# Layer-normed graph neural network with five GRU steps and residual add

A Trainium2 kernel in raw Bass, and a series of changes to it. Each change is traced through the code, then its result is given.

The kernel sorts the edges into 25 chunks of 512 target nodes, packs them into groups of 512 edges, and keeps the node states as scaled fp16 high and low halves in `hrows`, which holds two alternating copies. Seven layer-norm groups fill the first copy. In each of five steps the gpsimd queue gathers rows into `G`, the vector engine builds one-hot blocks in `OH`, and the tensor engine sums them per chunk in `ps_agg` and computes the GRU gates in `ps_r`, `ps_z`, `ps_in` and `ps_hn`. The scalar engine applies the activations and stores new rows through `rowbuf`; a final pass adds the state to `x`. Counting semaphores order the engines and their transfers, with `q` numbering the 125 chunk updates.

## The reference

~~~python
import numpy as np
import jax
import jax.numpy as jnp
def _softmax(x, axis=-1):
    return jax.nn.softmax(x, axis=axis)
def _gelu(x):
    return jax.nn.gelu(x, approximate=True)
def _silu(x):
    return jax.nn.silu(x)
def _sigmoid(x):
    return jax.nn.sigmoid(x)
def _layernorm(x, axis=-1, eps=1e-05):
    m = jnp.mean(x, axis=axis, keepdims=True)
    v = jnp.var(x, axis=axis, keepdims=True)
    return (x - m) / jnp.sqrt(v + eps)
def _scatter_add(tgt, idx, src, axis=0):
    return tgt.at[idx].add(src)
def _segment_sum(src, seg, n):
    return jax.ops.segment_sum(src, seg, n)
kernel_name = 'mk_gnn_preln_d1_gnn_r8_1a0c58'
def setup_inputs(seed: int=0):
    np.random.seed(seed)
    _w = jnp.asarray
    def _rec_inputs():
        import jax
        import jax.numpy as jnp
        _gk = jax.random.key(seed)
        x = -0.0003713 + 1 * jax.random.normal(jax.random.fold_in(_gk, 1), (12500, 128), jnp.float32)
        _s = jax.random.randint(jax.random.fold_in(_gk, 2), (100000,), 0, 12500, jnp.int32)
        _d = jax.random.randint(jax.random.fold_in(_gk, 3), (100000,), 0, 12500, jnp.int32)
        _loop = jnp.arange(12500, dtype=jnp.int32)
        src = jnp.concatenate([_s, _d, _loop])
        dst = jnp.concatenate([_d, _s, _loop])
        _o = jnp.argsort(dst, stable=True)
        src = src[_o]
        dst = dst[_o]
        return (x, src, dst)
    x, src, dst = _rec_inputs()
    def _L0_gnn_setup():
        import jax, jax.numpy as jnp
        import numpy as np
        N_NODES = 12500
        N_EDGES = 75000
        H = 128
        NUM_STEPS = 5
        key = jax.random.key(seed)
        ks = jax.random.split(key, 8)
        s = 0.05
        return {'x': jax.random.normal(ks[0], (N_NODES, H), dtype=jnp.float32), 'edge_index': jax.random.randint(ks[1], (2, N_EDGES), 0, N_NODES, dtype=jnp.int64), 'W_msg': jax.random.normal(ks[2], (H, H), dtype=jnp.float32) * s, 'b_msg': jax.random.normal(ks[3], (H,), dtype=jnp.float32) * s, 'W_ih': jax.random.normal(ks[4], (3 * H, H), dtype=jnp.float32) * s, 'W_hh': jax.random.normal(ks[5], (3 * H, H), dtype=jnp.float32) * s, 'b_ih': jax.random.normal(ks[6], (3 * H,), dtype=jnp.float32) * s, 'b_hh': jax.random.normal(ks[7], (3 * H,), dtype=jnp.float32) * s}
    _L0_gnn_all = _L0_gnn_setup()
    _L0_gnn_in = {k: v for k, v in _L0_gnn_all.items() if k in ('W_msg', 'b_msg', 'W_ih', 'W_hh', 'b_ih', 'b_hh')}
    del _L0_gnn_all
    return {'x': x, 'src': src, 'dst': dst, 'L0_gnn_W_msg': _L0_gnn_in['W_msg'], 'L0_gnn_b_msg': _L0_gnn_in['b_msg'], 'L0_gnn_W_ih': _L0_gnn_in['W_ih'], 'L0_gnn_W_hh': _L0_gnn_in['W_hh'], 'L0_gnn_b_ih': _L0_gnn_in['b_ih'], 'L0_gnn_b_hh': _L0_gnn_in['b_hh']}
def reference(x, src, dst, L0_gnn_W_msg, L0_gnn_b_msg, L0_gnn_W_ih, L0_gnn_W_hh, L0_gnn_b_ih, L0_gnn_b_hh):
    import jax
    import jax.numpy as jnp
    def _L0_gnn_ref(x, edge_index, W_msg, b_msg, W_ih, W_hh, b_ih, b_hh):
        import jax, jax.numpy as jnp
        import numpy as np
        N_NODES = 12500
        N_EDGES = 75000
        H = 128
        NUM_STEPS = 5
        num_nodes = x.shape[0]
        row, col = (edge_index[0], edge_index[1])
        def step(h, _):
            messages = h[col] @ W_msg.T + b_msg
            agg = jax.ops.segment_sum(messages, row, num_segments=num_nodes)
            gi = agg @ W_ih.T + b_ih
            gh = h @ W_hh.T + b_hh
            i_r, i_z, i_n = jnp.split(gi, 3, axis=-1)
            h_r, h_z, h_n = jnp.split(gh, 3, axis=-1)
            r = jax.nn.sigmoid(i_r + h_r)
            z = jax.nn.sigmoid(i_z + h_z)
            n = jnp.tanh(i_n + r * h_n)
            h_new = (1.0 - z) * n + z * h
            return (h_new, None)
        h, _ = jax.lax.scan(step, x, None, length=NUM_STEPS)
        return h
    edge_index = jnp.stack([src, dst])
    h = jnp.maximum(_layernorm(x, axis=-1), 0.0)
    x = x + _L0_gnn_ref(h, edge_index, L0_gnn_W_msg, L0_gnn_b_msg, L0_gnn_W_ih, L0_gnn_W_hh, L0_gnn_b_ih, L0_gnn_b_hh)
    return x
_drawn_inputs = setup_inputs
def setup_inputs(seed=0):
    import zlib
    import numpy as np
    out = dict(_drawn_inputs(seed))
    spreads = {}
    factors = {}
    for name, (base, spread) in spreads.items():
        noise = np.random.default_rng([zlib.crc32(name.encode()), seed]).standard_normal(out[name].shape)
        drawn = base * np.exp(spread * noise) if base else spread * noise
        out[name] = jnp.asarray(drawn.astype(out[name].dtype))
    for name, factor in factors.items():
        out[name] = (out[name] * factor).astype(out[name].dtype)
    return out
~~~

## The kernel

This version passes the check below.

~~~python
from contextlib import ExitStack
import concourse.bass as bass
from concourse import mybir
ALU = mybir.AluOpType
ACT = mybir.ActivationFunctionType
AX_X = mybir.AxisListType.X
F32 = mybir.dt.float32
F16 = mybir.dt.float16
BF16 = mybir.dt.bfloat16
I32 = mybir.dt.int32
U16 = mybir.dt.uint16
P = 128
STEPS = 5
CHUNK = 512
GROUP = 4
ISETS = 4
PRIME = ISETS // 2
OHR = 4 * GROUP
SCALE = 2048.0
EPS = 1e-5
SC_HALF = 8
NO_NODE = 1023
def build_gnn(nc, x, src, dst, W_msg, b_msg, W_ih, W_hh, b_ih, b_hh, out):
    N, H = x.shape
    E = src.shape[0]
    assert H == P
    NCH = -(-N // CHUNK)
    NPAD = NCH * CHUNK
    NT = -(-N // P)
    K = -(-E // (P * 2 * SC_HALF)) * 2 * SC_HALF
    FULL = E // K
    REM = E - FULL * K
    assert FULL == P - 1
    GE = GROUP * P
    GMAX = -(-((P * K) // GE + NCH) // ISETS) * ISETS
    T = GMAX * GROUP
    LNT = 14
    assert NT % LNT == 0
    NLN = NT // LNT
    NFULL = N // P
    NREM = N - NFULL * P
    rec_dram = nc.dram_tensor("rec_dram", (P * T, 1), I32, kind="Internal").ap()
    hrows = nc.dram_tensor("hrows", (2 * NPAD, 2 * H), F16, kind="Internal").ap()
    with ExitStack() as ctx:
        def sb(name, shape, dt):
            return ctx.enter_context(nc.sbuf_tensor(name, shape, dt))
        def psum(name, shape, dt):
            return ctx.enter_context(nc.psum_tensor(name, shape, dt))
        def sem(name):
            return ctx.enter_context(nc.semaphore(name))
        ps_agg = psum("ps_agg", [P, 2 * CHUNK], F32)
        ps_r = psum("ps_r", [P, CHUNK], F32)
        ps_z = psum("ps_z", [P, CHUNK], F32)
        ps_in = psum("ps_in", [P, CHUNK], F32)
        ps_hn = psum("ps_hn", [P, CHUNK], F32)
        ps_rows = psum("ps_rows", [P, 8 * P], F16)
        ps_deg = psum("ps_deg", [P, CHUNK], F32)
        early = sb("early", [P, 4 * K], I32)
        src_sb = early[:, 0:K]
        dst_sb = early[:, K:2 * K]
        chunk_i = early[:, 2 * K:3 * K]
        scan = early[:, 3 * K:4 * K].bitcast(F32)
        idx_tab = early[:, 0:2 * T]
        loc_tab = early[:, 2 * T:3 * T].bitcast(F32)
        mid = sb("mid", [P, 3 * K], I32)
        pos = mid[:, 0:K].bitcast(F32)
        pos_i = mid[:, K:2 * K]
        rec = mid[:, 2 * K:3 * K]
        pos_hi = chunk_i
        chunk_b = sb("chunk_b", [P, K], BF16)
        mask = sb("mask", [P, K], U16)
        rec_sb = sb("rec_sb", [P, T], I32)
        fill = rec_sb
        sc_pos = sb("sc_pos", [P, 2 * SC_HALF], I32)
        sc_rec = sb("sc_rec", [P, 2 * SC_HALF], I32)
        iota_i = sb("iota_i", [P, CHUNK], I32)
        iota_h = sb("iota_h", [P, CHUNK], F16)
        iota_f = sb("iota_f", [P, P], F32)
        part_i = sb("part_i", [P, 1], I32)
        part_f = sb("part_f", [P, 1], F32)
        ident = sb("ident", [P, P], F32)
        ident_h = sb("ident_h", [P, P], F16)
        before = sb("before", [P, P], F32)
        ones_f = sb("ones_f", [P, P], F32)
        ones_h = sb("ones_h", [P, 1], F16)
        zeros_h = sb("zeros_h", [1, CHUNK], F16)
        cnt = sb("cnt", [P, NCH], F32)
        base = sb("base", [P, NCH], F32)
        grp_i = sb("grp_i", [P, NCH], I32)
        grp_f = sb("grp_f", [P, NCH], F32)
        cum = sb("cum", [P, 2, NCH], F32)
        start_f = sb("start_f", [P, NCH], F32)
        chunk_end = sb("chunk_end", [P, NCH + 1], I32)
        wmsg_sb = sb("wmsg_sb", [P, P], F32)
        wih_sb = sb("wih_sb", [P, 3, P], F32)
        whh_sb = sb("whh_sb", [P, 3, P], F32)
        wihT = sb("wihT", [P, 3 * P], F32)
        whhT = sb("whhT", [P, 3 * P], F32)
        wfT = sb("wfT", [P, 3 * P], F32)
        cdeg = sb("cdeg", [1, 3 * P], F32)
        bmsg_sb = sb("bmsg_sb", [P, 1], F32)
        bih_sb = sb("bih_sb", [P, 3], F32)
        bhh_sb = sb("bhh_sb", [P, 3], F32)
        bsum = sb("bsum", [P, 3], F32)
        hT = sb("hT", [P, NPAD], F32)
        deg = sb("deg", [1, NPAD], F32)
        xg = sb("xg", [P, 2, LNT, P], F32)
        stats = sb("stats", [P, 6], F32)
        mv = sb("mv", [P, LNT, 2], F32)
        std = sb("std", [P, LNT], F32)
        rstd = sb("rstd", [P, LNT], F32)
        lnrow = sb("lnrow", [P, LNT, 2, P], F16)
        idx_slot = sb("idx_slot", [P, ISETS * GROUP], I32)
        G = sb("G", [P, 2 * GROUP * 2 * H], F16)
        OH = mid[:, 0:OHR * CHUNK // 2].bitcast(F16)
        srz = lnrow[:].rearrange("p t a k -> p (t a k)").bitcast(F32)
        S = srz[:, 0:CHUNK]
        r_sb = srz[:, CHUNK:2 * CHUNK]
        z_sb = srz[:, 2 * CHUNK:3 * CHUNK]
        t_sb = sb("t_sb", [P, CHUNK], F32)
        n_sb = sb("n_sb", [P, CHUNK], F32)
        hi = sb("hi", [P, CHUNK], F16)
        lo = sb("lo", [P, CHUNK], F16)
        rowbuf = iota_i[:].bitcast(F16)
        edges_padded = sem("edges_padded")
        edges_loaded = sem("edges_loaded")
        fill_ready = sem("fill_ready")
        zeros_ready = sem("zeros_ready")
        zeros_stored = sem("zeros_stored")
        rec_filled = sem("rec_filled")
        weights_loaded = sem("weights_loaded")
        iota_done = sem("iota_done")
        consts_ready = sem("consts_ready")
        dve_step = sem("dve_step")
        counts_ready = sem("counts_ready")
        prefix_ready = sem("prefix_ready")
        mask_step = sem("mask_step")
        rank_step = sem("rank_step")
        chunk_masked = sem("chunk_masked")
        chunk_ranked = sem("chunk_ranked")
        chunk_placed = sem("chunk_placed")
        pos_cleared = sem("pos_cleared")
        pos_ready = sem("pos_ready")
        slots_filled = [sem("slots_filled_0"), sem("slots_filled_1")]
        scattered = [sem("scattered_0"), sem("scattered_1")]
        rec_loaded = sem("rec_loaded")
        tables_ready = sem("tables_ready")
        x_loaded = [sem("x_loaded_0"), sem("x_loaded_1")]
        var_ready = sem("var_ready")
        std_ready = sem("std_ready")
        ln_step = sem("ln_step")
        lnT_ready = sem("lnT_ready")
        lnT_copied = sem("lnT_copied")
        ln_rows_ready = sem("ln_rows_ready")
        w_turned = sem("w_turned")
        w_copied = sem("w_copied")
        idx_loaded = [sem(f"idx_loaded_{i}") for i in range(ISETS)]
        pool_turns = sem("pool_turns")
        gathered = [[sem(f"gathered_{a}_{j}") for j in range(GROUP)] for a in range(2)]
        oh_ready = sem("oh_ready")
        groups_done = sem("groups_done")
        agg_done = sem("agg_done")
        s_ready = sem("s_ready")
        gates_done = sem("gates_done")
        rz_ready = sem("rz_ready")
        t_done = sem("t_done")
        t2_ready = sem("t2_ready")
        n_ready = sem("n_ready")
        upd_step = sem("upd_step")
        h_ready = sem("h_ready")
        rows_turned = sem("rows_turned")
        rows_copied = sem("rows_copied")
        rows_stored = sem("rows_stored")
        fin_rows = [sem("fin_rows_0"), sem("fin_rows_1")]
        fin_step = sem("fin_step")
        fin_ready = sem("fin_ready")
        out_stored = sem("out_stored")
        block = ctx.enter_context(nc.Block())
        def x_tiles(t, g, first):
            lo_row = g * LNT * P
            n_full = min(LNT, NFULL - g * LNT)
            pieces = [(t[lo_row:lo_row + n_full * P, :].rearrange("(t p) f -> p t f", p=P), first[:, 0:n_full, :])]
            if n_full < LNT:
                pieces.append((t[NFULL * P:N, :], first[0:NREM, n_full, :]))
            return pieces
        def fin_bufs(b):
            return early[:, b * LNT * P:(b + 1) * LNT * P].bitcast(F16).rearrange("p (t k) -> p t k", k=2 * H)
        PIECES = [len(x_tiles(x, g, xg[:, 0])) for g in range(NLN)]
        def store_ln(sp, g):
            sp.wait_ge(ln_rows_ready, g + 1)
            at = g * LNT * P
            sp.dma_start(hrows[at:at + LNT * P, :].rearrange("(t p) k -> p t k", p=P),
                         lnrow[:].rearrange("p t a k -> p t (a k)")).then_inc(rows_stored, 16)
        def store_out(sp, g):
            sp.wait_ge(fin_ready, g + 1)
            for rows, tile in x_tiles(out, g, xg[:, g % 2]):
                sp.dma_start(rows, tile).then_inc(out_stored, 16)
        @block.sync
        def _(sp):
            sp.wait_ge(edges_padded, 2)
            for flat, tile in ((src, src_sb), (dst, dst_sb)):
                sp.dma_start(tile[0:FULL, :], flat[0:FULL * K].rearrange("(p k) -> p k", k=K)).then_inc(edges_loaded, 16)
                sp.dma_start(tile[FULL:P, 0:REM], flat[FULL * K:E].rearrange("(a k) -> a k", a=1)).then_inc(edges_loaded, 16)
            sp.wait_ge(fill_ready, 1)
            sp.dma_start(rec_dram.rearrange("(p t) o -> p (t o)", p=P), fill[:]).then_inc(rec_filled, 16)
            sp.wait_ge(zeros_ready, 1)
            zeros = hT[:].bitcast(F16)
            sp.dma_start(hrows[NPAD:2 * NPAD, :].rearrange("(p r) k -> p (r k)", p=P), zeros).then_inc(zeros_stored, 16)
            sp.dma_start(hrows[NT * P:NPAD, :].rearrange("(p r) k -> p (r k)", p=P),
                         zeros[:, 0:(NPAD - NT * P) // P * 2 * H]).then_inc(zeros_stored, 16)
            sp.dma_start(wmsg_sb[:], W_msg).then_inc(weights_loaded, 16)
            sp.dma_start(wih_sb[:], W_ih.rearrange("(g p) k -> p g k", p=P)).then_inc(weights_loaded, 16)
            sp.dma_start(whh_sb[:], W_hh.rearrange("(g p) k -> p g k", p=P)).then_inc(weights_loaded, 16)
            sp.dma_start(bmsg_sb[:], b_msg.rearrange("(p o) -> p o", o=1)).then_inc(weights_loaded, 16)
            for g in range(3):
                sp.dma_start(bih_sb[:, g:g + 1], b_ih[g * P:(g + 1) * P].rearrange("(p o) -> p o", o=1)).then_inc(weights_loaded, 16)
                sp.dma_start(bhh_sb[:, g:g + 1], b_hh[g * P:(g + 1) * P].rearrange("(p o) -> p o", o=1)).then_inc(weights_loaded, 16)
            for g in range(NLN):
                if g >= 2:
                    sp.wait_ge(ln_rows_ready, g - 1)
                    sp.wait_ge(lnT_copied, (g - 1) * LNT)
                for rows, tile in x_tiles(x, g, xg[:, g % 2]):
                    sp.dma_start(tile, rows).then_inc(x_loaded[g % 2], 16)
                if g >= 1:
                    store_ln(sp, g - 1)
            store_ln(sp, NLN - 1)
            for h in range(2):
                sp.wait_ge(scattered[h], 16 * SC_HALF * (K // (2 * SC_HALF)))
            sp.dma_start(rec_sb[:], rec_dram.rearrange("(p t) o -> p (t o)", p=P)).then_inc(rec_loaded, 16)
            sp.wait_ge(tables_ready, 1)
            total = sp.value_load(chunk_end[0:1, NCH:NCH + 1], min_val=1, max_val=GMAX)
            with sp.Fori(0, STEPS) as s:
                with sp.Fori(0, total, ISETS) as g:
                    for i in range(ISETS):
                        n = s * total + g + i + 1
                        for j in range(GROUP):
                            sp.wait_ge(gathered[i % 2][j], ((n + 1 - i % 2) // 2) * 16)
                        sp.dma_start(idx_slot[:, i * GROUP:(i + 1) * GROUP],
                                     idx_tab[:, bass.ds((s % 2) * T + (g + i).with_bounds(max_val=GMAX - 1) * GROUP, GROUP)]
                                     ).then_inc(idx_loaded[i], 16)
            sp.wait_ge(rows_stored, 16 * (NLN + STEPS * NCH))
            par = STEPS % 2
            for g in range(NLN):
                if g >= 2:
                    sp.wait_ge(fin_ready, g - 1)
                    sp.wait_ge(out_stored, 16 * sum(PIECES[:g - 1]))
                at = par * NPAD + g * LNT * P
                sp.dma_start(fin_bufs(g % 2), hrows[at:at + LNT * P, :].rearrange("(t p) k -> p t k", p=P)).then_inc(fin_rows[g % 2], 16)
                for rows, tile in x_tiles(x, g, xg[:, g % 2]):
                    sp.dma_start(tile, rows).then_inc(fin_rows[g % 2], 16)
                if g >= 1:
                    store_out(sp, g - 1)
            store_out(sp, NLN - 1)
            sp.wait_ge(out_stored, 16 * sum(PIECES))
        @block.gpsimd
        def _(pool):
            nc.gpsimd.iota(iota_i[:], pattern=[[1, CHUNK]], base=0, channel_multiplier=0).then_inc(iota_done, 1)
            nc.gpsimd.iota(part_i[:], pattern=[[0, 1]], base=0, channel_multiplier=1).then_inc(iota_done, 1)
            pool.wait_ge(iota_done, 2)
            for turn in range(PRIME):
                for k in range(2 * GROUP):
                    if turn:
                        pool.wait_ge(gathered[k // GROUP][k % GROUP], 16 * turn)
                    nc.gpsimd.indirect_dma_start(G[:, k * 2 * H:(k + 1) * 2 * H].bitcast(F32), None, x,
                                                 bass.IndirectOffsetOnAxis(ap=part_i[:, 0:1], axis=0)
                                                 ).then_inc(gathered[k // GROUP][k % GROUP], 16)
            pool.wait_ge(rec_filled, 16)
            with pool.Fori(1, K // (2 * SC_HALF) + 1) as i:
                for h in range(2):
                    pool.wait_ge(slots_filled[h], i)
                    pool.sem_inc(pool_turns, 1)
                    for j in range(h * SC_HALF, (h + 1) * SC_HALF):
                        nc.gpsimd.indirect_dma_start(
                            rec_dram, bass.IndirectOffsetOnAxis(ap=sc_pos[:, j:j + 1], axis=0),
                            sc_rec[:, j:j + 1], None).then_inc(scattered[h], 16)
            pool.wait_ge(rows_stored, 16 * NLN)
            pool.wait_ge(zeros_stored, 32)
            pool.wait_ge(tables_ready, 1)
            total = pool.value_load(chunk_end[0:1, NCH:NCH + 1], min_val=1, max_val=GMAX)
            with pool.Fori(0, STEPS) as s:
                pool.wait_ge(rows_stored, s * (16 * NCH) + 16 * NLN)
                first = pool.snap(s * total * 8)
                with pool.Fori(first + 8 * ISETS, first + total * 8 + 8 * ISETS, 8 * ISETS) as v:
                    for i in range(ISETS):
                        pool.wait_ge(groups_done, (v // 8) + i)
                        pool.wait_ge(idx_loaded[i], v // 2)
                        pool.sem_inc(pool_turns, 1)
                        for j in range(GROUP):
                            k, m = (i % 2) * GROUP + j, i * GROUP + j
                            nc.gpsimd.indirect_dma_start(
                                G[:, k * 2 * H:(k + 1) * 2 * H], None, hrows,
                                bass.IndirectOffsetOnAxis(ap=idx_slot[:, m:m + 1], axis=0)).then_inc(gathered[i % 2][j], 16)
        @block.scalar
        def _(act):
            def fill_half(i, h, wait):
                if wait is not None:
                    act.wait_ge(scattered[h], wait)
                col = i * (2 * SC_HALF) + h * SC_HALF
                lo_c, hi_c = h * SC_HALF, (h + 1) * SC_HALF
                nc.scalar.copy(sc_pos[:, lo_c:hi_c], pos_i[:, bass.ds(col, SC_HALF)])
                nc.scalar.copy(sc_rec[:, lo_c:hi_c], rec[:, bass.ds(col, SC_HALF)]).then_inc(slots_filled[h], 1)
            TURNS = K // (2 * SC_HALF)
            act.wait_ge(pos_ready, 1)
            for h in range(2):
                fill_half(0, h, None)
            cuts = [1] + [TURNS * (g + 1) // (NLN + 2) for g in range(NLN)] + [TURNS]
            for n in range(NLN + 1):
                with act.Fori(cuts[n], cuts[n + 1]) as i:
                    for h in range(2):
                        fill_half(i, h, i * (16 * SC_HALF))
                if n < NLN:
                    act.wait_ge(var_ready, n + 1)
                    nc.scalar.activation(std[:], mv[:, :, 1], ACT.Sqrt).then_inc(std_ready, 1)
            def scale_sum(q, first):
                act.wait_ge(agg_done, q)
                if first is not None:
                    nc.scalar.copy(deg[0:1, bass.ds(first, CHUNK)], ps_deg[0:1, :])
                nc.scalar.mul(S, ps_agg[:, bass.ds((q % 2) * CHUNK, CHUNK)], 1.0 / SCALE).then_inc(s_ready, 1)
            def gates(q):
                act.wait_ge(gates_done, q)
                act.wait_ge(h_ready, q)
                nc.scalar.activation(r_sb, ps_r[:], ACT.Sigmoid, bias=bsum[:, 0:1])
                nc.scalar.activation(z_sb, ps_z[:], ACT.Sigmoid, bias=bsum[:, 1:2]).then_inc(rz_ready, 1)
            def new(q):
                act.wait_ge(t2_ready, q)
                nc.scalar.activation(n_sb[:], t_sb[:], ACT.Tanh, bias=bih_sb[:, 2:3]).then_inc(n_ready, 1)
            def rows(q, s, c):
                act.wait_ge(rows_turned, q + 1)
                act.wait_ge(rows_stored, q * 16 + (16 * NLN - 16))
                nc.scalar.copy(rowbuf, ps_rows[:]).then_inc(rows_copied, 1)
                act.wait_ge(rows_copied, q + 1)
                at = ((s + 1) % 2) * NPAD + c * CHUNK
                act.dma_start(hrows[bass.ds(at, CHUNK), :].rearrange("(b p) k -> p b k", p=P),
                              rowbuf.rearrange("p (b k) -> p b k", k=2 * H)).then_inc(rows_stored, 16)
            act.sem_inc(rows_copied, 1)
            def step(s, first):
                q0 = s * NCH + 1
                scale_sum(q0, 0 if first else None)
                gates(q0)
                with act.Fori(1, NCH) as c:
                    q = s * NCH + c + 1
                    new(q - 1)
                    scale_sum(q, c * CHUNK if first else None)
                    gates(q)
                    rows(q - 1, s, c - 1)
                new(s * NCH + NCH)
                rows(s * NCH + NCH, s, NCH - 1)
            step(0, True)
            with act.Fori(1, STEPS) as s:
                step(s, False)
        @block.tensor
        def _(pe):
            pe.sem_inc(groups_done, 5)
            pe.sem_inc(rows_turned, 1)
            pe.wait_ge(counts_ready, 1)
            pe.matmul(ps_r[:, 0:NCH], lhsT=ones_f[:], rhs=cnt[:], start=True, stop=True)
            pe.matmul(ps_z[:, 0:NCH], lhsT=before[:], rhs=cnt[:], start=True, stop=True).then_inc(prefix_ready, 1)
            pe.wait_ge(weights_loaded, 16 * 10)
            for g in range(3):
                pe.transpose(ps_in[:, g * P:(g + 1) * P], wih_sb[:, g, :], ident[:])
            for g in range(3):
                mm = pe.transpose(ps_hn[:, g * P:(g + 1) * P], whh_sb[:, g, :], ident[:])
            mm.then_inc(w_turned, 1)
            pe.wait_ge(w_copied, 1)
            pe.matmul(ps_in[:, 0:3 * P], lhsT=wmsg_sb[:], rhs=wihT[:], start=True, stop=True)
            pe.matmul(ps_hn[0:1, 0:3 * P], lhsT=bmsg_sb[:, 0:1], rhs=wihT[:], start=True, stop=True).then_inc(w_turned, 1)
            for g in range(NLN):
                pe.wait_ge(ln_rows_ready, g + 1)
                for t in range(LNT):
                    n = g * LNT + t
                    if n >= 2:
                        pe.wait_ge(lnT_copied, n - 1)
                    bank = ps_agg[:, (n % 2) * CHUNK:(n % 2) * CHUNK + P]
                    pe.transpose(bank, xg[:, g % 2, t, :], ident[:]).then_inc(lnT_ready, 1)
            pe.wait_ge(w_copied, 3)
            pe.wait_ge(lnT_copied, NT)
            pe.wait_ge(tables_ready, 1)
            def sums(q, n0, c, first):
                start = pe.value_load(chunk_end[0:1, bass.ds(c, 1)], min_val=0, max_val=GMAX)
                end = pe.value_load(chunk_end[0:1, bass.ds(c + 1, 1)], min_val=1, max_val=GMAX)
                pe.wait_ge(s_ready, q)
                bank = ps_agg[:, bass.ds((q % 2) * CHUNK, CHUNK)]
                pe.matmul(bank, lhsT=zeros_h[0:1, 0:P], rhs=zeros_h[:], start=True, stop=False)
                if first:
                    pe.matmul(ps_deg[0:1, :], lhsT=zeros_h[0:1, 0:1], rhs=zeros_h[:], start=True, stop=False)
                with pe.Fori(start + n0, end + n0) as n:
                    pe.wait_ge(oh_ready, n)
                    for j in range(GROUP):
                        pe.wait_ge(gathered[0][j], ((n + 1) // 2) * 16 + 16 * PRIME)
                        pe.wait_ge(gathered[1][j], (n // 2) * 16 + 16 * PRIME)
                        g_at = (((n + 1) % 2) * GROUP + j) * (2 * H)
                        hot = OH[:, bass.ds(((n % (OHR // GROUP)) * GROUP + j) * CHUNK, CHUNK)]
                        pe.matmul(bank, lhsT=G[:, bass.ds(g_at, H)], rhs=hot, start=False, stop=False)
                        if first:
                            pe.matmul(ps_deg[0:1, :], lhsT=ones_h[:, 0:1], rhs=hot, start=False, stop=False)
                        mm = pe.matmul(bank, lhsT=G[:, bass.ds(g_at + H, H)], rhs=hot, start=False, stop=False)
                    mm.then_inc(groups_done, 1)
                if first:
                    pe.matmul(ps_deg[0:1, :], lhsT=zeros_h[0:1, 0:1], rhs=zeros_h[:], start=False, stop=True)
                pe.matmul(bank, lhsT=zeros_h[0:1, 0:P], rhs=zeros_h[:], start=False, stop=True).then_inc(agg_done, 1)
            def gates(q, c, before=True):
                pe.wait_ge(s_ready, q + 1)
                if before:
                    pe.wait_ge(t2_ready, q - 1)
                    pe.wait_ge(rz_ready, q - 1)
                cols = bass.ds(c * CHUNK, CHUNK)
                h_c, d_c = hT[:, cols], deg[0:1, cols]
                for g, bank in ((0, ps_r), (1, ps_z)):
                    w = slice(g * P, (g + 1) * P)
                    pe.matmul(bank[:], lhsT=wfT[:, w], rhs=S, start=True, stop=False)
                    pe.matmul(bank[:], lhsT=whhT[:, w], rhs=h_c, start=False, stop=False)
                    pe.matmul(bank[:], lhsT=cdeg[0:1, w], rhs=d_c, start=False, stop=True)
                w = slice(2 * P, 3 * P)
                pe.matmul(ps_hn[:], lhsT=whhT[:, w], rhs=h_c, start=True, stop=True)
                pe.matmul(ps_in[:], lhsT=wfT[:, w], rhs=S, start=True, stop=False)
                pe.matmul(ps_in[:], lhsT=cdeg[0:1, w], rhs=d_c, start=False, stop=True).then_inc(gates_done, 1)
            def turn(q):
                pe.wait_ge(h_ready, q + 1)
                pe.wait_ge(rows_copied, q)
                for b in range(4):
                    for a, part in enumerate((hi, lo)):
                        mm = pe.transpose(ps_rows[:, (2 * b + a) * P:(2 * b + a + 1) * P], part[:, b * P:(b + 1) * P], ident_h[:])
                mm.then_inc(rows_turned, 1)
            pe.sem_inc(s_ready, 1)
            total = pe.value_load(chunk_end[0:1, NCH:NCH + 1], min_val=1, max_val=GMAX)
            def step(s, first):
                n0 = pe.snap(s * total + 1) if not first else 1
                q0 = s * NCH + 1
                sums(q0, n0, 0, first)
                gates(q0, 0, before=not first)
                with pe.Fori(1, NCH) as c:
                    q = s * NCH + c + 1
                    sums(q, n0, c, first)
                    gates(q, c)
                    turn(q - 1)
                turn(s * NCH + NCH)
            step(0, True)
            with pe.Fori(1, STEPS) as s:
                step(s, False)
        @block.vector
        def _(dve):
            done = [0]
            def link(ins):
                done[0] += 1
                ins.then_inc(dve_step, 1)
                dve.wait_ge(dve_step, done[0])
            nc.vector.memset(src_sb[96:P, REM:K], NPAD - 1).then_inc(edges_padded, 1)
            nc.vector.memset(dst_sb[96:P, REM:K], 0).then_inc(edges_padded, 1)
            nc.vector.memset(fill[:], NO_NODE).then_inc(fill_ready, 1)
            dve.sem_inc(h_ready, 1)
            nc.vector.memset(ones_f[:], 1.0)
            nc.vector.memset(ones_h[:], 1.0)
            nc.vector.memset(zeros_h[:], 0.0)
            nc.vector.memset(hT[:], 0.0).then_inc(zeros_ready, 1)
            dve.wait_ge(iota_done, 2)
            nc.vector.tensor_copy(iota_h[:], iota_i[:])
            nc.vector.tensor_copy(iota_f[:], iota_i[:, 0:P])
            link(nc.vector.tensor_copy(part_f[:], part_i[:]))
            nc.vector.tensor_scalar(ident[:], iota_f[:], part_f[:, 0:1], None, ALU.is_equal)
            nc.vector.tensor_scalar(ident_h[:], iota_f[:], part_f[:, 0:1], None, ALU.is_equal)
            link(nc.vector.tensor_scalar(before[:], iota_f[:], part_f[:, 0:1], None, ALU.is_gt))
            nc.vector.memset(pos, 0.0).then_inc(pos_cleared, 1)
            dve.wait_ge(edges_loaded, 64)
            link(nc.vector.tensor_scalar(chunk_i, src_sb, 9, None, ALU.logical_shift_right))
            link(nc.vector.tensor_copy(chunk_b[:], chunk_i))
            link(nc.vector.tensor_scalar(chunk_i, src_sb, CHUNK - 1, None, ALU.bitwise_and))
            link(nc.vector.scalar_tensor_tensor(out=rec, in0=dst_sb, scalar=10, in1=chunk_i,
                                                op0=ALU.logical_shift_left, op1=ALU.bitwise_or))
            with dve.Fori(0, NCH) as b:
                nc.vector.tensor_scalar(mask[:], chunk_b[:], iota_f[:, bass.ds(b, 1)], None, ALU.is_equal).then_inc(mask_step, 1)
                dve.wait_ge(mask_step, b + 1)
                nc.vector.tensor_reduce(cnt[:, bass.ds(b, 1)], mask[:], AX_X, ALU.add).then_inc(rank_step, 1)
                dve.wait_ge(rank_step, b + 1)
            dve.drain().then_inc(counts_ready, 1)
            dve.wait_ge(prefix_ready, 1)
            link(nc.vector.tensor_scalar(grp_f[:], ps_r[:, 0:NCH], float(GE - 1), float(GE), ALU.add, ALU.max))
            link(nc.vector.tensor_copy(grp_i[:], grp_f[:]))
            shift = GE.bit_length() - 1
            link(nc.vector.tensor_scalar(grp_i[:], grp_i[:], shift, None, ALU.logical_shift_right))
            link(nc.vector.tensor_copy(grp_f[:], grp_i[:]))
            link(nc.vector.tensor_copy(cum[:, 0, :], grp_i[:]))
            a, d = 0, 1
            while d < NCH:
                nc.vector.tensor_copy(cum[:, 1 - a, 0:d], cum[:, a, 0:d])
                link(nc.vector.tensor_tensor(cum[:, 1 - a, d:NCH], cum[:, a, d:NCH], cum[:, a, 0:NCH - d], ALU.add))
                a, d = 1 - a, 2 * d
            link(nc.vector.tensor_tensor(start_f[:], cum[:, a, :], grp_f[:], ALU.subtract))
            nc.vector.tensor_copy(chunk_end[:, 0:NCH], start_f[:])
            link(nc.vector.tensor_scalar(chunk_end[:, NCH:NCH + 1], cum[:, a, NCH - 1:NCH], float(ISETS - 1), None, ALU.add))
            link(nc.vector.tensor_scalar(chunk_end[:, NCH:NCH + 1], chunk_end[:, NCH:NCH + 1], 0x7FFFFFFF - (ISETS - 1), None, ALU.bitwise_and))
            link(nc.vector.tensor_scalar(base[:], start_f[:], float(GE), -1.0, ALU.mult, ALU.add))
            link(nc.vector.tensor_tensor(base[:], base[:], ps_z[:, 0:NCH], ALU.add))
            with dve.Fori(1, NCH + 1) as b:
                nc.vector.tensor_scalar(mask[:], chunk_b[:], iota_f[:, bass.ds(b - 1, 1)], None, ALU.is_equal).then_inc(chunk_masked, 1)
                dve.wait_ge(chunk_masked, b)
                nc.vector.tensor_tensor_scan(scan, mask[:], mask[:], base[:, bass.ds(b - 1, 1)], ALU.add, ALU.max).then_inc(chunk_ranked, 1)
                dve.wait_ge(pos_cleared, 1)
                dve.wait_ge(chunk_ranked, b)
                nc.vector.copy_predicated(pos, mask[:], scan).then_inc(chunk_placed, 1)
                dve.wait_ge(chunk_placed, b)
            link(nc.vector.tensor_copy(pos_i, pos))
            link(nc.vector.tensor_scalar(pos_hi, pos_i, 7, None, ALU.logical_shift_right))
            link(nc.vector.tensor_scalar(pos_i, pos_i, P - 1, None, ALU.bitwise_and))
            link(nc.vector.scalar_tensor_tensor(out=pos, in0=pos_i, scalar=float(T), in1=pos_hi, op0=ALU.mult, op1=ALU.add))
            nc.vector.tensor_copy(pos_i, pos).then_inc(pos_ready, 1)
            dve.wait_ge(w_turned, 1)
            nc.vector.tensor_copy(wihT[:], ps_in[:, 0:3 * P])
            nc.vector.tensor_copy(whhT[:], ps_hn[:, 0:3 * P]).then_inc(w_copied, 1)
            dve.wait_ge(w_turned, 2)
            nc.vector.tensor_copy(wfT[:], ps_in[:, 0:3 * P])
            nc.vector.tensor_copy(cdeg[:], ps_hn[0:1, 0:3 * P]).then_inc(w_copied, 1)
            nc.vector.tensor_tensor(bsum[:], bih_sb[:], bhh_sb[:], ALU.add).then_inc(w_copied, 1)
            loaded = [0, 0]
            for g in range(NLN):
                loaded[g % 2] += 16 * PIECES[g]
                xt = xg[:, g % 2]
                dve.wait_ge(x_loaded[g % 2], loaded[g % 2])
                for t in range(LNT):
                    link(nc.vector.bn_stats(stats[:], xt[:, t, :]))
                    link(nc.vector.bn_aggr(mv[:, t, :], stats[:]))
                link(nc.vector.tensor_scalar(mv[:, :, 1], mv[:, :, 1], EPS, None, ALU.add))
                dve.sem_inc(var_ready, 1)
                dve.wait_ge(std_ready, g + 1)
                link(nc.vector.reciprocal(rstd[:], std[:]))
                for t in range(LNT):
                    last = nc.vector.tensor_scalar(xt[:, t, :], xt[:, t, :], mv[:, t, 0:1], rstd[:, t:t + 1], ALU.subtract, ALU.mult)
                link(last)
                link(nc.vector.tensor_scalar(xt, xt, 0.0, None, ALU.max))
                if g >= 1:
                    dve.wait_ge(rows_stored, 16 * g)
                link(nc.vector.tensor_scalar(lnrow[:, :, 0, :], xt, SCALE, None, ALU.mult))
                nc.vector.scalar_tensor_tensor(out=lnrow[:, :, 1, :], in0=xt, scalar=SCALE, in1=lnrow[:, :, 0, :],
                                               op0=ALU.mult, op1=ALU.subtract).then_inc(ln_rows_ready, 1)
                dve.wait_ge(zeros_stored, 32)
                for t in range(LNT):
                    n = g * LNT + t
                    dve.wait_ge(lnT_ready, n + 1)
                    nc.vector.tensor_copy(hT[:, n * P:(n + 1) * P],
                                          ps_agg[:, (n % 2) * CHUNK:(n % 2) * CHUNK + P]).then_inc(lnT_copied, 1)
            dve.wait_ge(rec_loaded, 16)
            nc.vector.tensor_scalar(idx_tab[:, 0:T], rec_sb[:], 10, None, ALU.logical_shift_right)
            link(nc.vector.tensor_scalar(rec_sb[:], rec_sb[:], NO_NODE, None, ALU.bitwise_and))
            nc.vector.tensor_copy(loc_tab, rec_sb[:])
            link(nc.vector.tensor_scalar(idx_tab[:, T:2 * T], idx_tab[:, 0:T], float(NPAD), None, ALU.add))
            dve.drain().then_inc(tables_ready, 1)
            total = dve.value_load(chunk_end[0:1, NCH:NCH + 1], min_val=1, max_val=GMAX)
            def hots(n0, c):
                start = dve.value_load(chunk_end[0:1, bass.ds(c, 1)], min_val=0, max_val=GMAX)
                end = dve.value_load(chunk_end[0:1, bass.ds(c + 1, 1)], min_val=1, max_val=GMAX)
                with dve.Fori(start, end) as g:
                    n = dve.snap(g + n0)
                    dve.wait_ge(groups_done, n + 1)
                    for j in range(GROUP):
                        hot = OH[:, bass.ds(((n % (OHR // GROUP)) * GROUP + j) * CHUNK, CHUNK)]
                        ins = nc.vector.tensor_scalar(hot, iota_h[:], loc_tab[:, bass.ds(g * GROUP + j, 1)], None, ALU.is_equal)
                    ins.then_inc(oh_ready, 1)
            def update(q, c):
                h_c = hT[:, bass.ds(c * CHUNK, CHUNK)]
                dve.wait_ge(rz_ready, q)
                nc.vector.scalar_tensor_tensor(out=t_sb[:], in0=ps_hn[:], scalar=bhh_sb[:, 2:3], in1=r_sb,
                                               op0=ALU.add, op1=ALU.mult).then_inc(t_done, 1)
                dve.wait_ge(t_done, q)
                nc.vector.tensor_tensor(t_sb[:], ps_in[:], t_sb[:], ALU.add).then_inc(t2_ready, 1)
                dve.wait_ge(n_ready, q)
                nc.vector.tensor_tensor(t_sb[:], h_c, n_sb[:], ALU.subtract).then_inc(upd_step, 1)
                dve.wait_ge(upd_step, q * 4 - 3)
                nc.vector.tensor_tensor(t_sb[:], t_sb[:], z_sb, ALU.mult).then_inc(upd_step, 1)
                dve.wait_ge(upd_step, q * 4 - 2)
                nc.vector.tensor_tensor(h_c, n_sb[:], t_sb[:], ALU.add).then_inc(upd_step, 1)
                dve.wait_ge(upd_step, q * 4 - 1)
                dve.wait_ge(rows_turned, q)
                nc.vector.tensor_scalar(hi[:], h_c, SCALE, None, ALU.mult).then_inc(upd_step, 1)
                dve.wait_ge(upd_step, q * 4)
                nc.vector.scalar_tensor_tensor(out=lo[:], in0=h_c, scalar=SCALE, in1=hi[:],
                                               op0=ALU.mult, op1=ALU.subtract).then_inc(h_ready, 1)
            with dve.Fori(0, STEPS) as s:
                n0 = dve.snap(s * total + 1)
                hots(n0, 0)
                with dve.Fori(1, NCH) as c:
                    hots(n0, c)
                    update(s * NCH + c, c - 1)
                update(s * NCH + NCH, NCH - 1)
            loaded = [0, 0]
            for g in range(NLN):
                loaded[g % 2] += 16 * (1 + PIECES[g])
                dve.wait_ge(fin_rows[g % 2], loaded[g % 2])
                rows, xt = fin_bufs(g % 2), xg[:, g % 2]
                for part in range(2):
                    ins = nc.vector.scalar_tensor_tensor(out=xt, in0=rows[:, :, part * H:(part + 1) * H], scalar=1.0 / SCALE,
                                                         in1=xt, op0=ALU.mult, op1=ALU.add)
                    if part == 0:
                        link(ins)
                ins.then_inc(fin_ready, 1)
_INS = ["x", "src", "dst", "L0_gnn_W_msg", "L0_gnn_b_msg", "L0_gnn_W_ih", "L0_gnn_W_hh", "L0_gnn_b_ih", "L0_gnn_b_hh"]
def kernel(**inputs):
    import numpy as _np
    import concourse.bacc as _bacc
    from concourse import mybir as _mybir
    from concourse.bass_utils import run_bass_kernel_spmd as _run
    nc = _bacc.Bacc("TRN2", target_bir_lowering=False, num_devices=1)
    arrays, args = {}, []
    for name in _INS:
        a = _np.ascontiguousarray(inputs[name])
        arrays[f"in_{name}_dram"] = a
        args.append(nc.dram_tensor(f"in_{name}_dram", a.shape, _mybir.dt.from_np(a.dtype), kind="ExternalInput").ap())
    shape = inputs["x"].shape
    args.append(nc.dram_tensor("out_0_dram", shape, _mybir.dt.float32, kind="ExternalOutput").ap())
    build_gnn(nc, *args)
    r = _run(nc, [arrays], core_ids=[0])
    return r.results[0]["out_0_dram"]
~~~

## The check

Each version is built for the chip and then run in the instruction-level simulator with its race detector on. The run must end, and the outputs must be finite and agree with the reference within bounds. A version can fail by a data race (a PSUM bank conflict among them), a semaphore race, a deadlock, NaN or inf, wrong values, a read of memory that it has not written, or a refusal by the build. The simulator fills memory that was never written with NaN and refuses most reads of bytes that still belong to an earlier tile.

## Change 1, to the kernel above

~~~diff
--- before.py
+++ after.py
@@ -326,7 +326,8 @@
                 nc.scalar.activation(n_sb[:], t_sb[:], ACT.Tanh, bias=bih_sb[:, 2:3]).then_inc(n_ready, 1)
             def rows(q, s, c):
                 act.wait_ge(rows_turned, q + 1)
-                act.wait_ge(rows_stored, q * 16 + (16 * NLN - 16))
+                if q is not 1:
+                    act.wait_ge(rows_stored, (q - 1) * 16)
                 nc.scalar.copy(rowbuf, ps_rows[:]).then_inc(rows_copied, 1)
                 act.wait_ge(rows_copied, q + 1)
                 at = ((s + 1) % 2) * NPAD + c * CHUNK
~~~

The wait in the scalar engine's `rows` before the copy into `rowbuf` becomes `rows_stored` at `(q - 1) * 16`, without the `NLN` term, behind the Python test `q is not 1`. Two things are to be checked: whether that count is reached only after the previous store out of `rowbuf` has landed, and whether `q is not 1` selects the right branch for every `q` passed in.

The seven layer-norm stores each raise `rows_stored` by 16, and `pool.wait_ge(rows_stored, 16 * NLN)` holds the gathers behind them, so it stands at 112 before any chunk is summed. Store q out of `rowbuf` takes it to 112 + 16q. The copy for q = 2 waits for 16, which 112 already meets; in general the wait guarantees at most store q - 8. The other waits between store 1 and that copy, in `rows`, `new`, `scale_sum` and `gates`, count engine work, not stores. By the Trainium skill's page "DMA: Bandwidth & Descriptors", only a DMA's full completion count shows that it has finished, so store 1 may still be reading `rowbuf`.

`rows(q - 1, s, c - 1)` passes a loop expression, and the closing call passes the integer 25 in step 0 and an expression afterwards. None is the integer 1, so the test is always true and the wait is always issued, with its low threshold. Copy 2 overwrites `rowbuf` with nothing ordering it after store 1's read.

Verdict: it fails with a data race.

Result: the version failed with a data race.

~~~text
RaceCondition: Single-core race (core 0)
WRITE(iota_i) without proper synchronization with prior op READ(iota_i) that updates rows_stored to 128, but this WRITE only waited on rows_stored >= 112. The prior op is SDMA packets on HWDGE queue of Activation (qActDynamicHW) engines 0,1,2,3,4,5,6,7,8,9,10,11,12,13,14,15 (#0 on engine 0).
Prior Instruction I-888 : ACT DMACopy out=[dt.float16@hrows_set:R[Activation_tmp_886][[256, 128], [32768, 4], [1, 256]], R64[Activation_bcreg1_lo:Activation_bcreg1_hi]] in=[dt.float16@iota_i_set:[[1024, 128], [256, 4], [1, 256]], R64[Activation_bcreg1_lo:Activation_bcreg1_hi]] queue=qActDynamicHW mode=Copy oob_is_err=True cce_op=AluOpType.bypass single_packet=False ant_dge_precooked=True  update:S[rows_stored]+=16
[cut]
~~~

## Change 2, to the kernel above

This one passes the check and is taken as given; a later change starts from it.

~~~diff
--- before.py
+++ after.py
@@ -398,11 +398,10 @@
                 if first:
                     pe.matmul(ps_deg[0:1, :], lhsT=zeros_h[0:1, 0:1], rhs=zeros_h[:], start=False, stop=True)
                 pe.matmul(bank, lhsT=zeros_h[0:1, 0:P], rhs=zeros_h[:], start=False, stop=True).then_inc(agg_done, 1)
-            def gates(q, c, before=True):
+            def gates(q, c):
                 pe.wait_ge(s_ready, q + 1)
-                if before:
-                    pe.wait_ge(t2_ready, q - 1)
-                    pe.wait_ge(rz_ready, q - 1)
+                pe.wait_ge(t2_ready, q - 1) if q is not 1 else None
+                pe.wait_ge(rz_ready, q - 1) if q is not 1 else None
                 cols = bass.ds(c * CHUNK, CHUNK)
                 h_c, d_c = hT[:, cols], deg[0:1, cols]
                 for g, bank in ((0, ps_r), (1, ps_z)):
@@ -427,7 +426,7 @@
                 n0 = pe.snap(s * total + 1) if not first else 1
                 q0 = s * NCH + 1
                 sums(q0, n0, 0, first)
-                gates(q0, 0, before=not first)
+                gates(q0, 0)
                 with pe.Fori(1, NCH) as c:
                     q = s * NCH + c + 1
                     sums(q, n0, c, first)
~~~

## Change 3, on top of change 2

~~~diff
--- before.py
+++ after.py
@@ -152,6 +152,7 @@
         lnT_ready = sem("lnT_ready")
         lnT_copied = sem("lnT_copied")
         ln_rows_ready = sem("ln_rows_ready")
+        ln_rows_stored = sem("ln_rows_stored")
         w_turned = sem("w_turned")
         w_copied = sem("w_copied")
         idx_loaded = [sem(f"idx_loaded_{i}") for i in range(ISETS)]
@@ -190,7 +191,7 @@
             sp.wait_ge(ln_rows_ready, g + 1)
             at = g * LNT * P
             sp.dma_start(hrows[at:at + LNT * P, :].rearrange("(t p) k -> p t k", p=P),
-                         lnrow[:].rearrange("p t a k -> p t (a k)")).then_inc(rows_stored, 16)
+                         lnrow[:].rearrange("p t a k -> p t (a k)")).then_inc(ln_rows_stored, 16)
         def store_out(sp, g):
             sp.wait_ge(fin_ready, g + 1)
             for rows, tile in x_tiles(out, g, xg[:, g % 2]):
@@ -238,7 +239,7 @@
                         sp.dma_start(idx_slot[:, i * GROUP:(i + 1) * GROUP],
                                      idx_tab[:, bass.ds((s % 2) * T + (g + i).with_bounds(max_val=GMAX - 1) * GROUP, GROUP)]
                                      ).then_inc(idx_loaded[i], 16)
-            sp.wait_ge(rows_stored, 16 * (NLN + STEPS * NCH))
+            sp.wait_ge(rows_stored, 16 * STEPS * NCH)
             par = STEPS % 2
             for g in range(NLN):
                 if g >= 2:
@@ -273,12 +274,12 @@
                         nc.gpsimd.indirect_dma_start(
                             rec_dram, bass.IndirectOffsetOnAxis(ap=sc_pos[:, j:j + 1], axis=0),
                             sc_rec[:, j:j + 1], None).then_inc(scattered[h], 16)
-            pool.wait_ge(rows_stored, 16 * NLN)
+            pool.wait_ge(ln_rows_stored, 16 * NLN)
             pool.wait_ge(zeros_stored, 32)
             pool.wait_ge(tables_ready, 1)
             total = pool.value_load(chunk_end[0:1, NCH:NCH + 1], min_val=1, max_val=GMAX)
             with pool.Fori(0, STEPS) as s:
-                pool.wait_ge(rows_stored, s * (16 * NCH) + 16 * NLN)
+                pool.wait_ge(rows_stored, s * (16 * NCH))
                 first = pool.snap(s * total * 8)
                 with pool.Fori(first + 8 * ISETS, first + total * 8 + 8 * ISETS, 8 * ISETS) as v:
                     for i in range(ISETS):
@@ -326,7 +327,8 @@
                 nc.scalar.activation(n_sb[:], t_sb[:], ACT.Tanh, bias=bih_sb[:, 2:3]).then_inc(n_ready, 1)
             def rows(q, s, c):
                 act.wait_ge(rows_turned, q + 1)
-                act.wait_ge(rows_stored, q * 16 + (16 * NLN - 16))
+                if q is not 1:
+                    act.wait_ge(rows_stored, (q - 1) * 16)
                 nc.scalar.copy(rowbuf, ps_rows[:]).then_inc(rows_copied, 1)
                 act.wait_ge(rows_copied, q + 1)
                 at = ((s + 1) % 2) * NPAD + c * CHUNK
@@ -526,7 +528,7 @@
                 link(last)
                 link(nc.vector.tensor_scalar(xt, xt, 0.0, None, ALU.max))
                 if g >= 1:
-                    dve.wait_ge(rows_stored, 16 * g)
+                    dve.wait_ge(ln_rows_stored, 16 * g)
                 link(nc.vector.tensor_scalar(lnrow[:, :, 0, :], xt, SCALE, None, ALU.mult))
                 nc.vector.scalar_tensor_tensor(out=lnrow[:, :, 1, :], in0=xt, scalar=SCALE, in1=lnrow[:, :, 0, :],
                                                op0=ALU.mult, op1=ALU.subtract).then_inc(ln_rows_ready, 1)
~~~

The layer-norm stores get their own semaphore `ln_rows_stored`, and the waits on `rows_stored` are recounted for the scalar engine's stores alone. Two things are to be checked: whether each recounted wait covers every store that its reader or overwriter of `hrows`, `lnrow` or `rowbuf` depends on, and whether waits on `rows_stored` that evaluate to zero in the first pass are accepted and complete.

`store_ln` now raises only `ln_rows_stored`, to 112, and the 125 scalar stores raise `rows_stored` to 2000. Before group g overwrites `lnrow`, exactly g stores have been issued, and `16 * g` needs them all. The gpsimd wait for 112 puts step 0's gathers behind every layer-norm row, and `S`, `r_sb` and `z_sb`, which alias `lnrow`, are written only after sums of those gathers. Copy q waits for 16 * (q - 1), the full count of the stores issued before it. `s * (16 * NCH)` is 25 stores per finished step; step s's own stores need step s's gathers, so they cannot fill the count. The sync engine's 2000 is all 125 stores.

At s = 0 the gpsimd wait is for 0. Copy 1 receives a loop expression, passes the test and also waits for 0. The kernel counts `rows_stored` up from 0, so both complete at once. Step 0 needs no scalar store, and copy 1 has no earlier store out of `rowbuf` to await.

Verdict: it passes the check.

Result: the version passed the check.

## Change 4, to the kernel above

~~~diff
--- before.py
+++ after.py
@@ -238,7 +238,7 @@
                         sp.dma_start(idx_slot[:, i * GROUP:(i + 1) * GROUP],
                                      idx_tab[:, bass.ds((s % 2) * T + (g + i).with_bounds(max_val=GMAX - 1) * GROUP, GROUP)]
                                      ).then_inc(idx_loaded[i], 16)
-            sp.wait_ge(rows_stored, 16 * (NLN + STEPS * NCH))
+            sp.wait_ge(rows_stored, 16 * STEPS * NCH)
             par = STEPS % 2
             for g in range(NLN):
                 if g >= 2:
~~~

The sync engine's wait before the final pass drops the `NLN` term and becomes `rows_stored` at `16 * STEPS * NCH`. Two things are to be checked: whether that count is reached only after the last step's rows have all landed in `hrows`, and whether the readers of `idx_tab` and `loc_tab` are finished before `fin_bufs` loads over the same bytes of `early`.

Seven layer-norm stores and 125 scalar stores share `rows_stored`, so it ends at 112 + 2000 = 2112, and 2000 means store 118, chunk 17 of the last step. Group g = 6 reads rows 10752 to 12543 of the half, chunks 21 to 24, written by stores 122 to 125. The sync engine also awaits `fin_ready`, raised after the vector engine's `n_ready` wait at q = 125. The scalar engine issues `new` for 125 after copy 124, which waited for 124 * 16 + 96 = 2080, store 123. No line orders stores 124 and 125 before the load.

`fin_bufs(1)` covers columns 1792 to 3583 of `early`, 32 of them in `loc_tab`: groups 0 to 7, used up by chunk 7. The last `idx_tab` reads share the SP queue and the 128-partition split with the new loads. There, by the Trainium skill's page "DMA: Bandwidth & Descriptors", an earlier descriptor has finished reading when a later one completes. That place holds, but chunks 23 and 24 of `hrows` are read in a race.

Verdict: it fails with a data race.

Result: the version failed with a data race.

~~~text
RaceCondition: Single-core race (core 0)
READ(hrows) without proper synchronization with prior op WRITE(hrows) that updates rows_stored to 2096, but this READ only waited on rows_stored >= 2080. Both are SDMA packets (numbered per (queue, engine) ring, over the whole run, in the order their producers registered them): prior is packets on HWDGE queue of Activation (qActDynamicHW) engines 0,1,2,3,4,5,6,7,8,9,10,11,12,13,14,15 (#123 on engine 0); current is packets on HWDGE queue of SP (qSPDynamicHW) engines 0,1,2,3,4,5,6,7,8,9,10,11,12,13,14,15 (#2210 on engine 0): different DMA queues, and nothing but a waited semaphore orders packets [cut]
[cut]
~~~

## Change 5, to the kernel above

~~~diff
--- before.py
+++ after.py
@@ -278,7 +278,7 @@
             pool.wait_ge(tables_ready, 1)
             total = pool.value_load(chunk_end[0:1, NCH:NCH + 1], min_val=1, max_val=GMAX)
             with pool.Fori(0, STEPS) as s:
-                pool.wait_ge(rows_stored, s * (16 * NCH) + 16 * NLN)
+                pool.wait_ge(rows_stored, s * (16 * NCH))
                 first = pool.snap(s * total * 8)
                 with pool.Fori(first + 8 * ISETS, first + total * 8 + 8 * ISETS, 8 * ISETS) as v:
                     for i in range(ISETS):
~~~

The gpsimd wait at the head of each step drops the `16 * NLN` term and becomes `rows_stored` at `s * (16 * NCH)`. Two things are to be checked: whether the step-0 wait for zero completes with its gathers ordered by the waits ahead of the loop, and whether at each later step that count implies all rows of the previous step have landed in `hrows`.

At s = 0 the wait asks for 0 and completes at once. Ahead of the loop stand `pool.wait_ge(rows_stored, 16 * NLN)`, `pool.wait_ge(zeros_stored, 32)` and `pool.wait_ge(tables_ready, 1)`, which cover every row of the first half. Step 0's gathers are ordered.

`rows_stored` carries 112 from the layer-norm stores, so step 0's 25 scalar stores end at 512. At s = 1 the wait is for 400 = 112 + 18 * 16, store 18. The gathers also follow `groups_done`: within chunk 0 of step 1, that reaches at most the groups summed after `turn` for 25. That `turn` waited for `rows_copied` at 25, copy 24, and copy 24 waited for 24 * 16 + 96 = 480, store 23. Store 24 writes chunk 23, rows 11776 to 12287 of the second half. The edges arrive sorted by `dst` and keep that order within a chunk, so the last groups of chunk 0's roughly 8,700 edges gather those rows. Nothing orders those reads of `hrows` after store 24.

Verdict: it fails with a data race.

Result: the version failed with a data race.

~~~text
RaceCondition: Single-core race (core 0)
READ(hrows) without proper synchronization with prior op WRITE(hrows) that updates rows_stored to 496, but this READ only waited on rows_stored >= 480. Both are SDMA packets (numbered per (queue, engine) ring, over the whole run, in the order their producers registered them): prior is packets on HWDGE queue of Activation (qActDynamicHW) engines 0,1,2,3,4,5,6,7,8,9,10,11,12,13,14,15 (#23 on engine 0); current is packet #3471 on SWDGE queue 0 (qPoolDynamic) engine 8: different DMA queues, and nothing but a waited semaphore orders packets across queues. Remedy: wait the earlier DMA's semaphore be [cut]
[cut]
~~~
